# A change to a kernel

A Trainium2 kernel in raw Bass. Each change is traced through the code before it is run; then its result is given, and at the end why.

## The inputs

From the reference program:

~~~python
kernel_name = 'mk_xattn_ffn_d1_seqx_r8_9e6e47'
~~~

The reference program's inputs, by name, type and shape:

~~~text
x: float32 [16, 128, 256]
fside_S2_0: float32 [128]
ctx_2048: float32 [16, 128, 256]
L0_xattn_k: float32 [16, 256]
L0_ffn_Wg: float32 [16, 256]
L0_ffn_W1: float32 [16, 176, 256]
L0_ffn_W3: float32 [16, 176, 256]
L0_ffn_W2: float32 [16, 256, 176]
L0_ffn_Ws1: float32 [352, 256]
L0_ffn_Ws3: float32 [352, 256]
L0_ffn_Ws2: float32 [256, 352]
~~~

## The kernel

This version passes the check below. Parts that the changes do not touch are left out, as marked.

~~~python
from contextlib import ExitStack
import numpy as np
import concourse.bass as bass
from concourse import mybir
ALU = mybir.AluOpType
ACT = mybir.ActivationFunctionType
AX_X = mybir.AxisListType.X
F32 = mybir.dt.float32
BF16 = mybir.dt.bfloat16
I32 = mybir.dt.int32
U32 = mybir.dt.uint32
P = 128
B, D, L = 16, 128, 256
H, C = 16, 8
HH = H // 2
UNITS = B * D // P
LB = L // P
KV = HH * P
EPS = 1e-5
E, TOPK, G = 16, 4, 4
GE = E // G
TOP_G = 2
INTER = 176
HI = INTER // 2
NSH = 2
TOK = B * D
REGION = TOK + P
TILES = TOK * TOPK // P + E // 2
MIXED0, MIXED = 16, E // 2
HALF = P // 2
ROW = L + 2 * E
SW = NSH * INTER
CHUNKS = tuple((c, min(P, SW - c)) for c in range(0, SW, P))
GT = 4
GROUPS = UNITS // GT
TB = GT
BATCHES = UNITS // TB
ROUTE0 = 6
WARM_UP = 22
WARM_ON = 10
DEPTH = 4
LIVE = TILES
LATE = 8
W13, W2 = LB * 2 * INTER, 2 * L
LAST_SPAN = (6, 7, 8, 9)
PAIRS = UNITS // 2 - 2
SPANS = tuple((2 * i, 2) for i in range(PAIRS)) + tuple((u, 1) for u in range(2 * PAIRS, UNITS))
PACED = 8
ROUND = float(3 << 22)
def build(nc, x_d, ctx_d, ctxt_d, ctxr_d, toep_d, bias_d, wg_d, experts_d, ws13_d, ws2_d, out_d):
    rows_d = nc.dram_tensor("rows_scratch", ((E + 1) * REGION, ROW), F32, kind="Internal").ap()
    y_d = nc.dram_tensor("y_scratch", (TOPK * TOK + 2 * E * P, L), F32, kind="Internal").ap()
    with ExitStack() as ctx:
        def sb(name, shape, dt=F32):
            return ctx.enter_context(nc.sbuf_tensor(name, shape, dt))
        def sem(name):
            return ctx.enter_context(nc.semaphore(name))
        heads_ps = [ctx.enter_context(nc.psum_tensor(f"heads{i}", [P, 1024], F32)) for i in range(2)]
        bank = [heads_ps[i // 2][:, i % 2 * 512:(i % 2 + 1) * 512] for i in range(4)]
        bank += [ctx.enter_context(nc.psum_tensor(f"bank{i}", [P, 512], F32)) for i in range(4, 8)]
# ... lines 61 to 87 left out
        before = sb("before", [P, P], BF16)
# ... lines 89 to 100 left out
        slot_i = sb("slot_i", [P, UNITS, TOPK], I32)
        tile_e = sb("tile_e", [1, TILES], I32)
        tile_need = sb("tile_need", [1, 2], I32)
        other_e = sb("other_e", [1, MIXED], I32)
# ... lines 105 to 109 left out
        NE = TB * E
        SMALL = 160
        tmp = sb("route_tmp", [P, 13 * NE + SMALL])
        UE = UNITS * E
# ... lines 114 to 118 left out
        def carve(n):
            cut[0] += n
            return tf[:, cut[0] - n:cut[0]]
# ... lines 122 to 124 left out
        hid = [carve(INTER) for _ in range(2)]
        hid_tr = [carve(2 * P)[0:HI, :].rearrange("p (b n) -> p b n", b=2) for _ in range(2)]
        y_sb = [carve(L) for _ in range(DEPTH)]
        picked = carve(2 * DEPTH).rearrange("p (b i) -> p b i", i=2)
# ... lines 129 to 134 left out
        PAIR = 2 * TOPK * L
# ... lines 136 to 141 left out
                     + [kv_flat[:, i * (W13 + W2):(i + 1) * (W13 + W2)] for i in range(3)]
                     + [rows[:].rearrange("p u r -> p (u r)")[:, 0:W13 + W2]])
        other_w13 = [mem[:, 0:W13].rearrange("p (b n) -> p b n", b=LB) for mem in other_mem]
        other_w2 = [mem[0:HI, W13:W13 + W2].rearrange("p (c n) -> p c n", c=2) for mem in other_mem]
        unit_sum = [bank[6 + i][:, 0:L] for i in range(2)]
        y_ps = [mem[:, :].rearrange("p (h l) -> p h l", l=L) for mem in heads_ps]
        o_ps = bank[4][:, 0:L]
        g_ps = bank[5][:, 0:L]
        tr_ps = bank[6][:, 0:L].rearrange("p (b n) -> p b n", b=LB)
        xn_ps = bank[7][:, 0:L].rearrange("p (b n) -> p b n", b=LB)
        logit_ps = bank[7][:, 256:256 + E]
        map_ps = [bank[7][0:1, at:at + TILES] for at in range(0, 5 * TILES, TILES)]
        rank_ps = [bank[i][:, at:at + NE].rearrange("p (t e) -> p t e", e=E) for i, at in
                   ((5, 256), (5, 256), (6, 0), (6, NE))]
        count_ps = bank[6][:, 256:256 + UNITS * E].rearrange("p (t e) -> p t e", e=E)
        up_ps = [bank[i][:, 0:2 * INTER] for i in (0, 1)]
        ht_ps = [bank[i][0:HI, 0:2 * P].rearrange("p (b n) -> p b n", b=2) for i in (2, 3)]
        dn_ps = [bank[i][:, 0:L] for i in (4, 5)]
        xt_ps = [bank[i][:, 0:L].rearrange("p (b n) -> p b n", b=LB) for i in (6, 7)]
        wait_taken = sem("wait_taken")
        toep_in = [sem(f"toep_in{n}") for n in range(4)]
        bias_in, wg_in, wsh_in, w_in = sem("bias_in"), sem("wg_in"), sem("wsh_in"), sem("w_in")
        x_in = [sem(f"x_in{n}") for n in range(5)]
        ctr_in, cn_in, cr_in = ([sem(f"{n}{q}") for q in range(2)] for n in ("ctx_tr_in", "ctx_n_in", "ctx_rep_in"))
        const = sem("const")
        skipw_ready, sums_ready = sem("skipw_ready"), sem("sums_ready")
        m1, q1, e1, p1, b1 = sem("mean1"), sem("square1"), sem("vareps1"), sem("rstd1"), sem("shift1")
        v_ready, vc_ready, vt_ps = sem("v_ready"), sem("vc_ready"), sem("vt_ps")
        kv_ready, kv_even = sem("kv_ready"), sem("kv_even")
        conv_done, prod_ready, even_done, sum_done = sem("conv_done"), sem("prod_ready"), sem("even_done"), sem("sum_done")
        g_done, skip_ready, xa_ready, resid_ready = sem("g_done"), sem("skip_ready"), sem("xa_ready"), sem("resid_ready")
        m2, q2, e2, p2, b2 = sem("mean2"), sem("square2"), sem("vareps2"), sem("rstd2"), sem("shift2")
        row_ready, xt_done, xnt_all = sem("row_ready"), sem("xt_done"), sem("xnt_all")
        logits_done, logits_ready = sem("logits_done"), sem("logits_ready")
        r = sem("route_step")
        counted, pad_ready, owners_ready, map_done = sem("counted"), sem("pad_ready"), sem("owners_ready"), sem("map_done")
        mx_sub, exp_done, sel_ready, rank_done, slots_ready, map_ready, placed = (
            sem("mx_sub"), sem("exp_done"), sem("sel_ready"), sem("rank_done"), sem("slots_ready"), sem("map_ready"), sem("placed"))
        scattered, padded = sem("scattered"), sem("padded")
        s_up, s_silu, s_hid, s_down = sem("shared_up"), sem("shared_silu"), sem("shared_hid"), sem("shared_down")
        rows_in = [sem(f"rows_in{b}") for b in range(DEPTH)]
        xtr_ps, xtr_ready, up_done, silu_done, hid_ready, ht_done, htr_ready, dn_done = (
            sem("xtr_ps"), sem("xtr_ready"), sem("up_done"), sem("silu_done"), sem("hid_ready"), sem("ht_done"),
            sem("htr_ready"), sem("dn_done"))
        taken, dest_ready, z_added, y_ready = sem("taken"), sem("dest_ready"), sem("z_added"), sem("y_ready")
        y_sent = [sem(f"y_sent{b}") for b in range(DEPTH)]
        late_in = [sem(f"late_in{j}") for j in range(LATE)]
        sends_ready, unit_ps, unit_ready = sem("sends_ready"), sem("unit_ps"), sem("unit_ready")
        ten_in = sem("ten_in")
        back_in, last_in = sem("back_in"), [sem(f"last_in{i}") for i in range(4)]
        other_in = [sem(f"other_in{g}") for g in range(MIXED)]
        others_in = [sem(f"others_in{b}") for b in range(DEPTH)]
        added, finished = sem("added"), sem("finished")
        out_sent = sem("out_sent")
        block = ctx.enter_context(nc.Block())
        def v_forward(q):
            part = v[:, q, :]
            return bass.AP(part.tensor, part.offset + P - 1, [list(part.ap[0]), [P, LB], [-1, P]])
        def at_least(eng, s, n):
            if isinstance(n, int) and n <= 0:
                return
            eng.wait_ge(s, n)
        def part(eng):
            eng.sem_inc(wait_taken, 1)
        def routed(eng, step, until):
            for t in range(2 * DEPTH):
                step(t, t % DEPTH, t // DEPTH)
            for t in range(2 * DEPTH, until):
                step(t, t % DEPTH, t // DEPTH)
            static = LIVE - LATE - DEPTH
            with eng.Fori(until // DEPTH, static // DEPTH) as it:
                for b in range(DEPTH):
                    step(it * DEPTH + b, b, it)
            for t in range(static, LIVE):
                step(t, t % DEPTH, t // DEPTH)
        def is_late(t):
            return isinstance(t, int) and t >= LIVE - LATE
        def rows_of(t, b):
            return rows[:, UNITS - LIVE + t, :] if is_late(t) else xg[b]
        def rows_landed(eng, t, b, before):
            if is_late(t):
                eng.wait_ge(late_in[t - LIVE + LATE], 16)
            else:
                eng.wait_ge(rows_in[b], before * 16 + 16)
        def is_mixed(t):
            return isinstance(t, int) and MIXED0 <= t < MIXED0 + MIXED
        C_IDENT, C_SUM, C_BLOCKS, C_ALL = 4, 5, 8, 21
        @block.sync
        def _(sp):
            def load_x(lo, hi, landed):
                sp.dma_start(resid[:, lo:hi, :], x_d[lo:hi].rearrange("u p l -> p u l")).then_inc(landed, 16)
            def load_tr(u):
                if u >= 2:
                    sp.wait_ge(kv_ready, u - 1)
                sp.dma_start(ctx_tr[:, u % 2, :, :].rearrange("p b n -> p (b n)"), ctxt_d[u]).then_inc(ctr_in[u % 2], 16)
            def load_n(u):
                if u >= 2:
                    sp.wait_ge(skip_ready, u - 1)
                    sp.wait_ge(vc_ready, u - 1)
                sp.dma_start(ctx_n[:, u % 2, :], ctx_d[u]).then_inc(cn_in[u % 2], 16)
            def load_rep(u):
                if u >= 2:
                    sp.wait_ge(prod_ready, (u - 1) * 2)
                sp.dma_start(ctx_rep[:, u % 2, :, :].rearrange("p h l -> p (h l)"), ctxr_d[u]).then_inc(cr_in[u % 2], 16)
            def load_expert(e, landed):
                sp.dma_start(experts[:, bass.ds(e, 1), :], experts_d[:, bass.ds(e, 1), :]).then_inc(landed, 16)
            def load_toep(q):
                for part in range(2):
                    h = q * HH + part * HH // 2
                    sp.dma_start(toep[:, h:h + HH // 2, :], toep_d[:, h:h + HH // 2, :]).then_inc(toep_in[2 * q + part], 16)
# ... lines 252 to 278 left out
            for e in range(E):
                at = sp.value_load(pad_at[0:1, e:e + 1], min_val=0, max_val=E * REGION)
                sp.dma_start(rows_d[bass.ds(at, P)], pad_row[:, 0, :]).then_inc(padded, 16)
            sp.wait_ge(map_ready, 1)
            sp.wait_ge(padded, 16 * (E + 1))
            def gather(t, b, before):
                if not (isinstance(t, int) and t < DEPTH):
                    sp.wait_ge(xtr_ps, t - (DEPTH - 1))
                    sp.wait_ge(taken, t - (DEPTH - 1))
                at = sp.value_load(tile_row[0:1, bass.ds(t, 1)], min_val=0, max_val=E * REGION)
                if isinstance(t, int) and t in (0, DEPTH):
                    need = sp.value_load(tile_need[0:1, t // DEPTH:t // DEPTH + 1], min_val=16 * TOPK * PACED, max_val=16 * TOPK * UNITS)
                    sp.wait_ge(scattered, need)
                if is_mixed(t):
                    sp.dma_start(xg[b][0:HALF], rows_d[bass.ds(at, HALF)]).then_inc(rows_in[b], 16)
                    also = sp.value_load(other_row[0:1, t - MIXED0:t - MIXED0 + 1], min_val=0, max_val=E * REGION + HALF)
                    sp.dma_start(xg[b][HALF:P], rows_d[bass.ds(also, HALF)]).then_inc(others_in[b], 16)
                else:
                    sp.dma_start(xg[b], rows_d[bass.ds(at, P)]).then_inc(rows_in[b], 16)
            def load_other(g):
                if g < 4:
                    sp.wait_ge(s_up, GROUPS * len(CHUNKS))
                elif g < 7:
                    sp.wait_ge(s_down, UNITS)
                e = sp.value_load(other_e[0:1, g:g + 1], min_val=0, max_val=E - 1)
                sp.dma_start(other_mem[g], experts_d[:, bass.ds(e, 1), :].rearrange("p a n -> p (a n)")).then_inc(other_in[g], 16)
            y_v = y_d[0:TOPK * TOK].rearrange("(u p k) l -> p u (k l)", k=TOPK, p=P)
            def sends_of(i, b):
                return sp.value_load(tile_row[0:1, bass.ds(i * DEPTH + (TILES + b), 1)],
                                     min_val=16, max_val=16 * (LIVE // DEPTH))
            def read_back(i, u0, units, into, signal, sends=None):
                if sends is None:
                    sends = [sends_of(i, b) for b in range(DEPTH)]
                for b in range(DEPTH):
                    sp.wait_ge(y_sent[b], sends[b])
                sp.dma_start(into.rearrange("p k u l -> p u (k l)"), y_v[:, bass.ds(u0, units), :]).then_inc(signal, 16)
            def send_out(u0, units):
                sp.dma_start(out_d[bass.ds(u0, units)].rearrange("u p l -> p u l"), resid[:, bass.ds(u0, units), :]
                             ).then_inc(out_sent, 16)
            def store(i, u0, units):
                sp.wait_ge(finished, i + 1)
                send_out(u0, units)
            def gathers(m, lo, hi):
                for j in range(lo, hi):
                    gather(m * 8 + j, j % DEPTH, m * 2 + j // DEPTH)
            def late_gather(j):
                t = LIVE - LATE + j
                at = sp.value_load(tile_row[0:1, t:t + 1], min_val=0, max_val=E * REGION)
                sp.dma_start(rows[:, UNITS - LATE + j, :], rows_d[bass.ds(at, P)]).then_inc(late_in[j], 16)
            others_at = {5: (0,), 7: (1,), 8: (2,), 9: (3,), 10: (4,), 11: (5,), 13: (6,), 14: (7,)}
            late_at = {25: 0, 27: 1, 29: 2, 31: 3}
            for m in range(4):
                for j in range(8):
                    t = m * 8 + j
                    gathers(m, j, j + 1)
                    if t == 2 * DEPTH - 1:
                        sp.wait_ge(scattered, 16 * TOPK * UNITS)
                    for g in others_at.get(t, ()):
                        load_other(g)
                    if t in late_at:
                        late_gather(late_at[t])
            for b in range(DEPTH):
                gathers(4, b, b + 1)
            sp.wait_ge(sends_ready, 1)
            read_back(0, 0, 2, back, back_in)
            for b in range(DEPTH):
                gathers(4, DEPTH + b, DEPTH + b + 1)
                late_gather(DEPTH + b)
            def round_of(m):
                sends = []
                for b in range(DEPTH):
                    gathers(m, b, b + 1)
                    sends.append(sends_of(m - 4, b))
                store(m - 5, m * 2 - 10, 2)
                read_back(m - 4, m * 2 - 8, 2, back, back_in, sends)
                gathers(m, DEPTH, 2 * DEPTH)
            with sp.Fori(5, 8) as m:
                round_of(m)
            sends = [sends_of(4, b) for b in range(DEPTH)]
            store(3, 6, 2)
            read_back(4, 8, 2, back, back_in, sends)
            read_back(5, 10, 2, back_ten, ten_in)
            sends = {i: [sends_of(i, b) for b in range(DEPTH)] for i in LAST_SPAN}
            for i in range(4):
                read_back(LAST_SPAN[i], 12 + i, 1, back_last[i], last_in[i], sends[LAST_SPAN[i]])
            store(4, 8, 2)
            store(5, 10, 2)
            for i in range(4):
                if i % 2 == 0:
                    sp.wait_ge(unit_ready, i // 2 + 1)
                    send_out(12 + i, 1)
                else:
                    store(6 + i // 2, 12 + i, 1)
            sp.wait_ge(out_sent, 16 * 10)
            for b in range(DEPTH):
                sp.wait_ge(y_sent[b], 16 * ((LIVE - 1 - b) // DEPTH + 1))
        @block.scalar
        def _(act):
            def moments(x, ln, u, m, sq, e):
                nc.scalar.activation(spread[:], x, ACT.Identity, scale=-1.0 / L, accum_out=ln[:, u, 0:1]).then_inc(m, 1)
                act.wait_ge(m, u + 1)
                nc.scalar.activation(spread[:], x, ACT.Square, bias=ln[:, u, 0:1], accum_out=ln[:, u, 1:2]
                                     ).then_inc(sq, 1)
                act.wait_ge(sq, u + 1)
                nc.scalar.activation(ln[:, u, 2:3], ln[:, u, 1:2], ACT.Identity, scale=1.0 / L, bias=eps[:]
                                     ).then_inc(e, 1)
            def moments1(u):
                act.wait_ge(x_in[0 if u < 2 else 1 if u < 4 else u // 4 + 1], 16)
                moments(resid[:, u, :], ln1, u, m1, q1, e1)
            def moments2(u):
                act.wait_ge(resid_ready, u + 1)
                moments(resid[:, u, :], ln2, u, m2, q2, e2)
            def shift1(u):
                act.wait_ge(p1, u + 1)
                nc.scalar.activation(ln1[:, u, 4:5], ln1[:, u, 0:1], ACT.Identity, scale=ln1[:, u, 3:4]).then_inc(b1, 1)
            def shift2(u):
                act.wait_ge(p2, u + 1)
                nc.scalar.activation(ln2[:, u, 4:5], ln2[:, u, 0:1], ACT.Identity, scale=ln2[:, u, 3:4]).then_inc(b2, 1)
            def norm1(u):
                act.wait_ge(b1, u + 1)
                if u >= 2:
                    act.wait_ge(vt_ps, u - 1)
                    act.wait_ge(vc_ready, u - 1)
                nc.scalar.activation(v_forward(u % 2), resid[:, u, :].rearrange("p (b n) -> p b n", b=LB), ACT.Identity,
                                     bias=ln1[:, u, 4:5], scale=ln1[:, u, 3:4]).then_inc(v_ready, 1)
            def norm2(u):
                act.wait_ge(b2, u + 1)
                nc.scalar.activation(rows[:, u, 0:L], resid[:, u, :], ACT.Identity,
                                     bias=ln2[:, u, 4:5], scale=ln2[:, u, 3:4]).then_inc(row_ready, 1)
            def copy_xn(u):
                act.wait_ge(xt_done, u + 1)
                nc.scalar.activation(xn_tr_all[:, u, :, :], xn_ps, ACT.Copy).then_inc(xnt_all, 1)
            def copy_logits(u):
                act.wait_ge(logits_done, u + 1)
                nc.scalar.activation(logits[:, u, :], logit_ps, ACT.Copy).then_inc(logits_ready, 1)
            def exponentials(b):
                act.wait_ge(mx_sub, b + 1)
                nc.scalar.activation(tmp[:, NE:2 * NE], tmp[:, 0:NE], ACT.Exp).then_inc(exp_done, 1)
# ... lines 417 to 439 left out
            def src_tr(w, p):
                if not (isinstance(w, int) and w < 2):
                    act.wait_ge(up_done, w - 1)
                act.wait_ge(xtr_ps, w + 1)
                nc.scalar.activation(x_tr[p], xt_ps[p], ACT.Copy).then_inc(xtr_ready, 1)
            def silu(w, p):
                act.wait_ge(up_done, w + 1)
                if not (isinstance(w, int) and w < 2):
                    act.wait_ge(hid_ready, w - 1)
                nc.scalar.activation(act1[p], up_ps[p][:, 0:INTER], ACT.Silu).then_inc(silu_done, 1)
            def store_y(t, p, b, before):
                act.wait_ge(dn_done, t + 1)
                at_least(act, y_sent[b], before * 16)
                nc.scalar.activation(y_sb[b], dn_ps[p], ACT.Copy).then_inc(y_ready, 1)
            def silu_shared(s):
                rows_c = CHUNKS[s % len(CHUNKS)][1]
                act.wait_ge(s_up, s + 1)
                if s >= 2:
                    act.wait_ge(s_hid, s - 1)
                nc.scalar.activation(act_s[s % 2][0:rows_c, :], bank[2 * (s % 2)][0:rows_c, :], ACT.Silu
                                     ).then_inc(s_silu, 1)
# ... lines 461 to 479 left out
            def routed_step(t, b, before):
                p = b % 2
                silu(t, p)
                if not (isinstance(t, int) and t == LIVE - 1):
                    src_tr(t + 1, 1 - p)
                if not (isinstance(t, int) and t == 0):
                    store_y(t - 1, 1 - p, (b - 1) % DEPTH, before if b >= 1 else before - 1)
            routed(act, routed_step, 2 * DEPTH)
            store_y(LIVE - 1, (LIVE - 1) % 2, (LIVE - 1) % DEPTH, (LIVE - 1) // DEPTH)
            for i in range(2):
                act.wait_ge(unit_ps, i + 1)
                nc.scalar.activation(resid[:, 12 + 2 * i, :], unit_sum[i], ACT.Copy).then_inc(unit_ready, 1)
        @block.gpsimd
        def _(pool):
            n = [0]
            def done(ins):
                n[0] += 1
                ins.then_inc(const, 1)
                pool.wait_ge(const, n[0])
# ... lines 499 to 510 left out
            def rstd1(u):
                pool.wait_ge(e1, u + 1)
                nc.gpsimd.tensor_tensor(ln1[:, u, 3:4], ln1[:, u, 2:3], neg_half[:], ALU.pow).then_inc(p1, 1)
            def rstd2(u):
                pool.wait_ge(e2, u + 1)
                nc.gpsimd.tensor_tensor(ln2[:, u, 3:4], ln2[:, u, 2:3], neg_half[:], ALU.pow).then_inc(p2, 1)
            def v_ctx(u):
                pool.wait_ge(v_ready, u + 1)
                if u >= 2:
                    pool.wait_ge(g_done, u - 1)
                pool.wait_ge(cn_in[u % 2], 16 * (u // 2 + 1))
                nc.gpsimd.tensor_tensor(vc[:, u % 2, :].rearrange("p (b n) -> p b n", b=LB), v_forward(u % 2),
                                        ctx_n[:, u % 2, :].rearrange("p (b n) -> p b n", b=LB), ALU.mult
                                        ).then_inc(vc_ready, 1)
            def x_work(u):
                pool.wait_ge(xa_ready, u + 1)
                pool.wait_ge(skip_ready, u + 1)
                nc.gpsimd.tensor_tensor(resid[:, u, :], resid[:, u, :], skip[:, u % 2, :], ALU.add
                                        ).then_inc(resid_ready, 1)
            def scatter(u, choices):
                pool.wait_ge(slots_ready, u // TB + 1)
                pool.wait_ge(placed, u // TB + 1)
                pool.wait_ge(row_ready, u + 1)
                for k in choices:
                    pool.indirect_dma_start(
                        rows_d, bass.IndirectOffsetOnAxis(ap=slot_i[:, u, k:k + 1].bitcast(U32), axis=0),
                        rows[:, u, :], None).then_inc(scattered, 16)
            def routing_constants():
# ... lines 539 to 580 left out
            def send(t, b):
                pool.wait_ge(y_ready, t + 1)
                pool.wait_ge(dest_ready, t + 1)
                part(pool)
                pool.indirect_dma_start(
                    y_d, bass.IndirectOffsetOnAxis(ap=dest_i[b][:, 0:1].bitcast(U32), axis=0),
                    y_sb[b], None,
                    bounds_check=TOPK * TOK - 1, oob_is_err=False).then_inc(y_sent[b], 16)
            with pool.Fori(0, LIVE // DEPTH) as it:
                for b in range(DEPTH):
                    send(it * DEPTH + b, b)
        @block.vector
        def _(dve):
# ... lines 594 to 616 left out
            def product(u, par):
                dve.wait_ge(conv_done, 2 * u + par + 1)
                if par == 0:
                    dve.wait_ge(cr_in[u % 2], 16 * (u // 2 + 1))
                if u >= 1:
                    dve.wait_ge(sum_done if par else even_done, u)
                nc.vector.tensor_tensor(prod[:, par, :, :], y_ps[par], ctx_rep[:, u % 2, par::2, :],
                                        ALU.mult).then_inc(prod_ready, 1)
            def add_x(u):
                dve.wait_ge(sum_done, u + 1)
                nc.vector.tensor_tensor(resid[:, u, :], o_ps, resid[:, u, :], ALU.add).then_inc(xa_ready, 1)
            def skip_term(u):
                dve.wait_ge(g_done, u + 1)
                if u >= 2:
                    dve.wait_ge(resid_ready, u - 1)
                nc.vector.tensor_tensor(skip[:, u % 2, :], g_ps, ctx_n[:, u % 2, :], ALU.mult).then_inc(skip_ready, 1)
# ... lines 633 to 645 left out
            def then(ins):
                n[0] += 1
                ins.then_inc(r, 1)
                dve.wait_ge(r, n[0])
            def flat(i):
                return tmp[:, i * NE:(i + 1) * NE]
            def te(i):
                return flat(i).rearrange("p (t e) -> p t e", e=E)
            def tgg(i):
                return flat(i).rearrange("p (t g o) -> p t g o", g=G, o=G)
            def small(at, width):
                return tmp[:, 13 * NE + at:13 * NE + at + width]
            onehot = tmp[:, 9 * NE:13 * NE].rearrange("p (t k e) -> p t k e", t=TB, k=TOPK)
            wide = tmp[:, 4 * NE:8 * NE]
            def tiles_of(b):
                return slice(b * TB, (b + 1) * TB)
            def less_max(b):
                lg = logits[:, tiles_of(b), :]
                mx = small(0, TB)
                dve.wait_ge(logits_ready, (b + 1) * TB)
                then(nc.vector.tensor_reduce(mx, lg, AX_X, ALU.max))
                nc.vector.tensor_tensor(te(0), lg, mx.unsqueeze(2).to_broadcast([P, TB, E]),
                                        ALU.subtract).then_inc(mx_sub, 1)
            def scores(b):
                total, part_of = small(TB, TB), small(2 * TB, TB)
                dve.wait_ge(exp_done, b + 1)
                then(nc.vector.tensor_reduce(total, te(1), AX_X, ALU.add))
                then(nc.vector.reciprocal(part_of, total))
                then(nc.vector.tensor_tensor(te(3), te(1), part_of.unsqueeze(2).to_broadcast([P, TB, E]),
                                             ALU.mult))
# ... lines 676 to 687 left out
            def keep_groups(b):
                rank, top = small(64, TB * G), small(96, TB * G)
                then(nc.vector.tensor_reduce(rank, flat(5).rearrange("p (n o) -> p n o", o=G), AX_X, ALU.add))
                then(nc.vector.tensor_scalar(top, rank, TOP_G - 0.5, None, ALU.is_lt))
                kept = top.unsqueeze(2).to_broadcast([P, TB * G, GE])
                ng = lambda i: flat(i).rearrange("p (n i) -> p n i", i=GE)
                then(nc.vector.tensor_tensor(ng(4), ng(3), kept, ALU.mult))
                then(nc.vector.scalar_tensor_tensor(ng(5), kept, -1.0, ng(4), ALU.add, ALU.add))
            def choose(b):
                for t in range(TB):
                    last = nc.vector.max(top8[:, t, :], te(5)[:, t, :])
                then(last)
                for t in range(TB):
                    last = nc.vector.max_index(top_i[:, t, :], top8[:, t, :], te(5)[:, t, :])
                then(last)
            def choices(b):
                idx_f = small(128, TB * TOPK).rearrange("p (t k) -> p t k", k=TOPK)
                then(nc.vector.tensor_copy(idx_f, top_i[:, :, 0:TOPK]))
                then(nc.vector.tensor_tensor(onehot, idx_f.unsqueeze(3).to_broadcast([P, TB, TOPK, E]),
                                             io_e[:].unsqueeze(1).unsqueeze(1).to_broadcast([P, TB, TOPK, E]),
                                             ALU.is_equal))
            def marks(b):
                nc.vector.tensor_reduce(sel_bf[:, tiles_of(b), :], onehot.rearrange("p t k e -> p t e k"), AX_X, ALU.max
                                        ).then_inc(sel_ready, 1)
# ... lines 712 to 721 left out
            def slot_of_expert(b):
                dve.wait_ge(rank_done, b + 1)
                then(nc.vector.tensor_tensor(te(2), rank_ps[b],
                                             io_reg[:].unsqueeze(1).to_broadcast([P, TB, E]), ALU.add))
# ... lines 726 to 742 left out
            def in_units(m):
                return m.rearrange("p e u -> p u e")
# ... lines 745 to 764 left out
            def one_row(m):
                return m.rearrange("p u e -> p (u e)")
            def tile_places():
                nc.vector.tensor_tensor_scan(one_row(place_of), go_on[:, 1:2].to_broadcast([P, UE]), one_row(starts), -1.0,
                                             ALU.mult, ALU.add)
                then(nc.vector.tensor_tensor_scan(one_row(alone_of), go_on[:, 1:2].to_broadcast([P, UE]), one_row(alone), 0.0,
                                                  ALU.mult, ALU.add))
# ... lines 772 to 824 left out
            def last_places():
                for to, of in ((full_to, place_of), (alone_to, alone_of)):
                    nc.vector.tensor_copy(to[:, 0:PAIRS], of[0:1, 1:2 * PAIRS:2, E - 1])
                    last = nc.vector.tensor_copy(to[:, PAIRS:], of[0:1, 2 * PAIRS:UNITS, E - 1])
                then(last)
# ... lines 830 to 840 left out
            def last_counts():
                then(nc.vector.tensor_scalar(left, after, 1.0 / DEPTH, ROUND, ALU.mult, ALU.add))
                then(nc.vector.tensor_scalar(left, left, ROUND, float(DEPTH), ALU.subtract, ALU.mult))
                then(nc.vector.tensor_tensor(after, left, after, ALU.is_gt))
                then(nc.vector.scalar_tensor_tensor(left, after, -1.0 * DEPTH, left, ALU.mult, ALU.add))
                nc.vector.tensor_scalar(tile_row[:, TILES:].rearrange("p (i b) -> p i b", b=DEPTH), left, 16.0 / DEPTH, None,
                                        ALU.mult).then_inc(sends_ready, 1)
            def tile_map():
                dve.wait_ge(map_done, 1)
                last_of = past[:, 0:2]
                then(nc.vector.tensor_reduce(last_of, map_ps[2][:, 0:2 * DEPTH].rearrange("p (i b) -> p i b", b=DEPTH), AX_X,
                                             ALU.max))
                nc.vector.tensor_copy(tile_e[:], map_ps[0])
                some = slice(MIXED0, MIXED0 + MIXED)
                nc.vector.tensor_copy(other_e[:], map_ps[3][:, some])
                then(nc.vector.tensor_scalar(other_row[:], map_ps[4][:, some], float(E * REGION), None, ALU.add))
                nc.vector.tensor_scalar(tile_need[:], last_of, 1.0, 16.0 * TOPK, ALU.add, ALU.mult)
                nc.vector.tensor_scalar(tile_row[:, 0:TILES], map_ps[1], float(E * REGION), None, ALU.add).then_inc(map_ready, 1)
            for u in range(UNITS):
                b, stage = (u - ROUTE0) // TB, (u - ROUTE0) % TB
                if b >= 0 and stage == 0:
                    if b >= 1:
                        places(b - 1)
                    less_max(b)
                if b >= 0 and stage == 1:
                    scores(b)
                if b >= 0 and stage == 2:
                    keep_groups(b)
                    choose(b)
                if b >= 0 and stage == 3:
                    choices(b)
                    marks(b)
                product(u, 0)
                if u >= 1:
                    add_x(u - 1)
                if b >= 0 and stage == 3:
                    dve.wait_ge(g_done, u + 1)
                    slot_of_expert(b)
                if u + 1 < UNITS:
                    kv_blocks(u + 1)
                skip_term(u)
                if b >= 0 and stage == 1:
                    groups(b)
                if b >= 0 and stage == 3:
                    slots(b)
                product(u, 1)
            def hidden(t, p, b):
                dve.wait_ge(silu_done, t + 1)
                if not (isinstance(t, int) and t < 2):
                    dve.wait_ge(ht_done, t - 1)
                dve.wait_ge(taken, t + 1)
                nc.vector.scalar_tensor_tensor(hid[p], act1[p], picked[:, b, 0:1], up_ps[p][:, INTER:],
                                               ALU.mult, ALU.mult).then_inc(hid_ready, 1)
            def copy_h(w, p):
                dve.wait_ge(ht_done, w + 1)
                if not (isinstance(w, int) and w < 2):
                    dve.wait_ge(dn_done, w - 1)
                nc.vector.tensor_copy(hid_tr[p], ht_ps[p]).then_inc(htr_ready, 1)
            def hidden_shared(s):
                g, c = divmod(s, len(CHUNKS))
                rows_c = CHUNKS[c][1]
                dve.wait_ge(s_silu, s + 1)
                if g >= 2:
                    dve.wait_ge(s_down, GT * (g - 1))
                nc.vector.tensor_tensor(hid_s[g % 2][0:rows_c, c, :], act_s[s % 2][0:rows_c, :],
                                        bank[2 * (s % 2) + 1][0:rows_c, :], ALU.mult).then_inc(s_hid, 1)
            def add_z(u):
                dve.wait_ge(s_down, u + 1)
                nc.vector.tensor_tensor(resid[:, u, :], dn_ps[u % 2], resid[:, u, :], ALU.add).then_inc(z_added, 1)
            def take(t, b, before):
                src = rows_of(t, b)
                rows_landed(dve, t, b, before)
                if not (isinstance(t, int) and t < DEPTH):
                    dve.wait_ge(dest_ready, t + (1 - DEPTH))
                e = dve.value_load(tile_e[0:1, bass.ds(t, 1)], min_val=0, max_val=E - 1)
                gates = src[:, L:].rearrange("p (i e) -> p i e", e=E)
                if is_mixed(t):
                    dve.wait_ge(others_in[b], (t - MIXED0) // DEPTH * 16 + 16)
                    nc.vector.tensor_copy(picked[0:HALF, b, :].unsqueeze(2), gates[0:HALF, :, bass.ds(e, 1)])
                    e = dve.value_load(other_e[0:1, t - MIXED0:t - MIXED0 + 1], min_val=0, max_val=E - 1)
                    nc.vector.tensor_copy(picked[HALF:P, b, :].unsqueeze(2), gates[HALF:P, :, bass.ds(e, 1)]).then_inc(taken, 1)
                else:
                    nc.vector.tensor_copy(picked[:, b, :].unsqueeze(2), gates[:, :, bass.ds(e, 1)]).then_inc(taken, 1)
            def place(t, b, before):
                at_least(dve, y_sent[b], before * 16)
                nc.vector.tensor_copy(dest_i[b][:, 0:1], picked[:, b, 1:2]).then_inc(dest_ready, 1)
            add_x(UNITS - 1)
            hidden_shared(0)
            keep_groups(2)
            choose(2)
            choices(2)
            marks(2)
            hidden_shared(1)
            places(2)
            hidden_shared(2)
            slot_of_expert(2)
            slots(2)
            less_max(3)
            hidden_shared(3)
            add_z(0)
            add_z(1)
            scores(3)
# ... lines 943 to 980 left out
            def routed_step(t, b, before):
                take(t, b, before)
                if not (isinstance(t, int) and t == 0):
                    copy_h(t - 1, 1 - b % 2)
                hidden(t, b % 2, b)
                if isinstance(t, int) and t < 2:
                    add_z(UNITS - 2 + t)
                place(t, b, before)
# ... lines 989 to 999 left out
            def add_pair(i, u0, step):
                if step == 0:
                    dve.wait_ge(back_in, i * 16 + 16)
                add_part(i, resid[:, bass.ds(u0, 2), :], back, step)
            def add_ten():
                dve.wait_ge(ten_in, 16)
                for step in range(TOPK):
                    add_part(5, resid[:, 10:12, :], back_ten, step)
            def add_last(i):
                dve.wait_ge(last_in[i], 16)
                for step in range(TOPK):
                    add_part(6 + i // 2, resid[:, 12 + i:13 + i, :], back_last[i], step)
            def steps(m, lo, hi, pair=None, u0=None):
                for j in range(lo, hi):
                    routed_step(m * 8 + j, j % DEPTH, m * 2 + j // DEPTH)
                    if isinstance(m, int) and m == 0 and j in (2, 4):
                        (last_needs if j == 2 else last_counts)()
                    if pair is not None and 3 <= j <= 6:
                        add_pair(pair, u0, j - 3)
            for m in range(4):
# ... lines 1020 to 1022 left out
            steps(8, 0, 8, 4, 8)
            copy_h(LIVE - 1, (LIVE - 1) % 2)
            add_ten()
            add_last(1)
            add_last(3)
        @block.tensor
        def _(pe):
            def transpose_v(u):
                pe.wait_ge(v_ready, u + 1)
                if u >= 1:
                    pe.wait_ge(kv_ready, u)
                for blk in range(LB):
                    last = nc.tensor.transpose(tr_ps[:, blk, :], v[:, u % 2, blk * P:(blk + 1) * P], ident[:])
                last.then_inc(vt_ps, 1)
# ... lines 1037 to 1067 left out
            def skip_sum(u):
                if u == 0:
                    pe.wait_ge(skipw_ready, 2)
                pe.wait_ge(vc_ready, u + 1)
                if u >= 1:
                    pe.wait_ge(skip_ready, u)
                nc.tensor.matmul(g_ps, skip_w[:, u % 2, :], vc[:, u % 2, :], start=True, stop=True).then_inc(g_done, 1)
            def transpose_xn(u):
                pe.wait_ge(row_ready, u + 1)
                if u >= 1:
                    pe.wait_ge(xnt_all, u)
                    pe.wait_ge(logits_ready, u)
                for blk in range(LB):
                    last = nc.tensor.transpose(xn_ps[:, blk, :], rows[:, u, blk * P:(blk + 1) * P], ident[:])
                last.then_inc(xt_done, 1)
# ... lines 1083 to 1089 left out
                last.then_inc(logits_done, 1)
            def ranks(b):
                lo, hi = b * TB, (b + 1) * TB
                pe.wait_ge(sel_ready, b + 1)
                if b < 2:
                    pe.wait_ge(skip_ready, ROUTE0 + TB * b + 3)
                else:
                    pe.wait_ge(kv_ready, UNITS)
                nc.tensor.matmul(rank_ps[b], before[:], sel_bf[:, lo:hi, :], start=True, stop=False)
                for t in range(hi - 1):
                    to = max(t + 1, lo)
                    last = nc.tensor.matmul(rank_ps[b][:, to - lo:, :], ones[:],
                                            sel_bf[:, t:t + 1, :].to_broadcast([P, hi - to, E]),
                                            start=False, stop=t == hi - 2)
                last.then_inc(rank_done, 1)
            pe.wait_ge(const, C_IDENT)
            for _ in range(WARM_UP):
                nc.tensor.transpose(y_ps[1][:, 0, 0:P], ident[:], ident[:])
            transpose_v(0)
            for _ in range(WARM_ON):
                nc.tensor.transpose(y_ps[1][:, 0, 0:P], ident[:], ident[:])
            for u in range(UNITS):
                convolve(u, 0)
                if u >= 1:
                    sums(u - 1, 0)
                    sums(u - 1, 1)
                if u >= ROUTE0 and (u - ROUTE0) % TB == 3:
                    ranks((u - ROUTE0) // TB)
                skip_sum(u)
                if u + 1 < UNITS:
                    transpose_v(u + 1)
                if u >= 2:
                    transpose_xn(u - 2)
                convolve(u, 1)
                if u >= 2:
                    router(u - 2)
            expert_of = [pe.alloc_register(f"expert_of{b}") for b in range(DEPTH)]
            def up_w(e, blk):
                at = blk * 2 * INTER
                return experts[:, bass.ds(e, 1), at:at + 2 * INTER].rearrange("p a n -> p (a n)")
            def down_w(e, c):
                at = W13 + c * L
                return experts[0:HI, bass.ds(e, 1), at:at + L].rearrange("p a n -> p (a n)")
            def up(t, p, b):
                pe.reg_load(expert_of[b], tile_e[0:1, bass.ds(t, 1)])
                e = pe.snap(expert_of[b], min_val=0, max_val=E - 1)
                if not (isinstance(t, int) and t < 2):
                    pe.wait_ge(hid_ready, t - 1)
                pe.wait_ge(xtr_ready, t + 1)
                if is_mixed(t):
                    g = t - MIXED0
                    pe.wait_ge(other_in[g], 16)
                    for blk in range(LB):
                        if blk == 1:
                            turn_h(t - 1, 1 - p)
                        nc.tensor.matmul(up_ps[p][0:HALF], x_tr[p][:, blk, 0:HALF],
                                         up_w(e, blk),
                                         start=blk == 0, stop=blk == LB - 1)
                        last = nc.tensor.matmul(up_ps[p][HALF:P], x_tr[p][:, blk, HALF:P], other_w13[g][:, blk, :],
                                                start=blk == 0, stop=blk == LB - 1)
                    last.then_inc(up_done, 1)
                    return
                for blk in range(LB):
                    if blk == 1 and not (isinstance(t, int) and t == 0):
                        turn_h(t - 1, 1 - p)
                    last = nc.tensor.matmul(up_ps[p], x_tr[p][:, blk, :],
                                            up_w(e, blk),
                                            start=blk == 0, stop=blk == LB - 1)
                last.then_inc(up_done, 1)
            def turn_h(w, p):
                pe.wait_ge(hid_ready, w + 1)
                if not (isinstance(w, int) and w < 2):
                    pe.wait_ge(htr_ready, w - 1)
                for c in range(2):
                    last = nc.tensor.transpose(ht_ps[p][:, c, :], hid[p][:, c * HI:(c + 1) * HI], ident[:])
                last.then_inc(ht_done, 1)
            def turn_x(t, p, b, before):
                src = rows_of(t, b)
                rows_landed(pe, t, b, before)
                if is_mixed(t):
                    pe.wait_ge(others_in[b], (t - MIXED0) // DEPTH * 16 + 16)
                if not (isinstance(t, int) and t < 2):
                    pe.wait_ge(xtr_ready, t - 1)
                for blk in range(LB):
                    last = nc.tensor.transpose(xt_ps[p][:, blk, :], src[:, blk * P:(blk + 1) * P], ident[:])
                last.then_inc(xtr_ps, 1)
            def tile_lists():
                pe.wait_ge(owners_ready, 1)
                pe.wait_ge(logits_ready, UNITS)
                pe.wait_ge(xnt_all, UNITS)
                for i in range(5):
                    last = nc.tensor.transpose(map_ps[i], tmp[0:TILES, 8 + i:9 + i], ident[0:TILES, 0:TILES])
                last.then_inc(map_done, 1)
            def up_shared(s, half=None):
                g, c = divmod(s, len(CHUNKS))
                c0, rows_c = CHUNKS[c]
                if s >= 2:
                    pe.wait_ge(s_hid, s - 1)
                pe.wait_ge(xnt_all, GT * (g + 1))
                for w in (range(2) if half is None else (half,)):
                    for blk in range(LB):
                        last = nc.tensor.matmul(
                            bank[2 * (s % 2) + w][0:rows_c, :].rearrange("p (u n) -> p u n", u=GT),
                            ws13[:, blk, w, c0:c0 + rows_c], xn_tr_all[:, GT * g:GT * (g + 1), blk, :],
                            start=blk == 0, stop=blk == LB - 1)
                if half != 0:
                    last.then_inc(s_up, 1)
            def down_shared(u):
                g, i = divmod(u, GT)
                pe.wait_ge(s_hid, len(CHUNKS) * (g + 1))
                if u >= 2:
                    pe.wait_ge(z_added, u - 1)
                for c, (_, rows_c) in enumerate(CHUNKS):
                    last = nc.tensor.matmul(dn_ps[u % 2], hid_s[g % 2][0:rows_c, c, i * P:(i + 1) * P],
                                            ws2[0:rows_c, c, :], start=c == 0, stop=c == len(CHUNKS) - 1)
                last.then_inc(s_down, 1)
            def down(t, p, b):
                e = pe.snap(expert_of[b], min_val=0, max_val=E - 1)
                if not (isinstance(t, int) and t < 2):
                    pe.wait_ge(y_ready, t - 1)
                pe.wait_ge(htr_ready, t + 1)
                if is_mixed(t):
                    for c in range(2):
                        nc.tensor.matmul(dn_ps[p][0:HALF], hid_tr[p][:, c, 0:HALF],
                                         down_w(e, c),
                                         start=c == 0, stop=c == 1)
                        last = nc.tensor.matmul(dn_ps[p][HALF:P], hid_tr[p][:, c, HALF:P], other_w2[t - MIXED0][:, c, :],
                                                start=c == 0, stop=c == 1)
                    last.then_inc(dn_done, 1)
                    return
                for c in range(2):
                    last = nc.tensor.matmul(dn_ps[p], hid_tr[p][:, c, :],
                                            down_w(e, c),
                                            start=c == 0, stop=c == 1)
                last.then_inc(dn_done, 1)
            pe.wait_ge(wsh_in, 48)
            sums(UNITS - 1, 0)
            up_shared(0, 0)
            sums(UNITS - 1, 1)
            up_shared(0, 1)
            transpose_xn(UNITS - 2)
            up_shared(1)
            router(UNITS - 2)
            up_shared(2, 0)
            transpose_xn(UNITS - 1)
            up_shared(2, 1)
            ranks(2)
            router(UNITS - 1)
            up_shared(3)
            pe.wait_ge(xa_ready, UNITS)
            pe.wait_ge(skip_ready, UNITS)
            for s in range(4, GROUPS * len(CHUNKS) + 1):
                g, c = divmod(s - 1, len(CHUNKS))
                last_up = s == GROUPS * len(CHUNKS) - 1
                if last_up:
                    up_shared(s)
                    tile_lists()
                if c < 2:
                    down_shared(GT * (g - 1) + 2 * c)
                    down_shared(GT * (g - 1) + 2 * c + 1)
                if s == 6:
                    ranks(3)
                    nc.tensor.matmul(count_ps, ones[:], sel_bf[:], start=True, stop=True).then_inc(counted, 1)
                if s < GROUPS * len(CHUNKS) and not last_up:
                    up_shared(s)
            down_shared(UNITS - 4)
            down_shared(UNITS - 3)
            pe.wait_ge(w_in, 16 * E)
            pe.wait_ge(map_ready, 1)
            turn_x(0, 0, 0, 0)
            down_shared(UNITS - 2)
            def routed_step(t, b, before):
                p = b % 2
                up(t, p, b)
                if not (isinstance(t, int) and t == LIVE - 1):
                    turn_x(t + 1, 1 - p, (b + 1) % DEPTH, before + 1 if b == DEPTH - 1 else before)
                if isinstance(t, int) and t == 0:
                    down_shared(UNITS - 1)
                else:
                    if isinstance(t, int) and t < 3:
                        pe.wait_ge(z_added, UNITS - 2 + t)
                    down(t - 1, 1 - p, (b - 1) % DEPTH)
            routed(pe, routed_step, MIXED0 + MIXED + DEPTH)
            turn_h(LIVE - 1, (LIVE - 1) % 2)
            down(LIVE - 1, (LIVE - 1) % 2, (LIVE - 1) % DEPTH)
            pe.wait_ge(xtr_ready, LIVE)
            for i in range(2):
                pe.wait_ge(last_in[2 * i], 16)
                nc.tensor.matmul(unit_sum[i], ident[:], resid[:, 12 + 2 * i, :], start=True, stop=False)
                for k in range(TOPK):
                    last = nc.tensor.matmul(unit_sum[i], ident[:], back_last[2 * i][:, k, 0, :], start=False, stop=k == TOPK - 1)
                last.then_inc(unit_ps, 1)
def kernel(x, fside_S2_0, ctx_2048, L0_xattn_k, L0_ffn_Wg, L0_ffn_W1, L0_ffn_W3, L0_ffn_W2, L0_ffn_Ws1, L0_ffn_Ws3,
           L0_ffn_Ws2):
    import concourse.bacc as bacc
    from concourse.bass_utils import run_bass_kernel_spmd
    def tiles(a):
        a = np.asarray(a).reshape(B // 2, 2, 2, HH, C, L).transpose(0, 2, 3, 1, 4, 5)
        return a.reshape(UNITS, P, L)
    ctx_u = tiles(ctx_2048)
    ctx_g = np.asarray(ctx_2048).reshape(B // 2, 2, 2, HH, C, L).transpose(0, 2, 1, 4, 3, 5)
    up_w = np.concatenate([np.asarray(L0_ffn_W1), np.asarray(L0_ffn_W3)], axis=1)
    up_s = np.stack([np.asarray(L0_ffn_Ws1), np.asarray(L0_ffn_Ws3)])
    arrays = {
        "x_in": tiles(x),
        "ctx_in": ctx_u,
        "ctxt_in": ctx_u.reshape(UNITS, P, LB, P)[:, :, :, ::-1].transpose(0, 3, 2, 1).reshape(UNITS, P, L),
        "ctxr_in": np.repeat(ctx_g.reshape(UNITS, 2 * C, HH * L), C, axis=1),
        "toep_in": np.lib.stride_tricks.sliding_window_view(
            np.pad(np.asarray(L0_xattn_k), ((0, 0), (P - 1, 0))), L, axis=1).transpose(1, 0, 2),
        "bias_in": np.repeat(np.asarray(fside_S2_0).reshape(2, HH, 1, C), 2, axis=2).reshape(2, P).T,
        "wg_in": np.asarray(L0_ffn_Wg).T.reshape(LB, P, E).transpose(1, 0, 2),
        "experts_in": np.concatenate([
            up_w.reshape(E, 2 * INTER, LB, P).transpose(3, 0, 2, 1).reshape(P, E, W13),
            np.pad(np.asarray(L0_ffn_W2).reshape(E, L, 2, HI).transpose(3, 0, 2, 1).reshape(HI, E, W2),
                   ((0, P - HI), (0, 0), (0, 0)))], axis=2),
        "ws13_in": up_s.reshape(2, SW, LB, P).transpose(3, 2, 0, 1),
        "ws2_in": np.asarray(L0_ffn_Ws2).T,
    }
    arrays = {n: np.ascontiguousarray(a) for n, a in arrays.items()}
    nc = bacc.Bacc("TRN2", target_bir_lowering=False, num_devices=1, dynamic_dma_scratch_size=8192)
    ins = [nc.dram_tensor(n, a.shape, mybir.dt.from_np(a.dtype), kind="ExternalInput").ap() for n, a in arrays.items()]
    out = nc.dram_tensor("out", (UNITS, P, L), F32, kind="ExternalOutput").ap()
# ... lines 1313 to 1317 left out
~~~

## The check

Each version is built for the chip and then run in the instruction-level simulator with its race detector on. The run must end, and the outputs must be finite and agree with the reference within bounds. A version can fail by a data race, a semaphore race, a deadlock, NaN or inf, wrong values, a read of memory that it has not written, or a refusal by the build. The simulator fills memory that was never written with NaN and refuses most reads of bytes that still belong to an earlier tile. The race detector takes semaphore waits and drains, with what follows from them, as order. Queue order serves between TensorE's matmuls and transposes, except in the row-tile case below; on another engine it does not order a compute instruction's write after an earlier compute instruction's read, whatever the distance. It also counts as data races, when nothing orders them, two engines on one PSUM bank and 32-partition quadrant, reads included; two matmuls from different row tiles of one tiling mode into one bank and quadrant; and two Pool instructions in which different Q7 cores both read or both write the same 16 partitions, the cores being counted from each operand's start partition. A wait on an engine's compute instruction covers its earlier compute instructions. Most reads of SBUF or PSUM bytes last written under another tensor's name are refused, padding included.

## Change 1, to the kernel above

~~~diff
--- before.py
+++ after.py
@@ -183,6 +183,7 @@
         xtr_ps, xtr_ready, up_done, silu_done, hid_ready, ht_done, htr_ready, dn_done = (
             sem("xtr_ps"), sem("xtr_ready"), sem("up_done"), sem("silu_done"), sem("hid_ready"), sem("ht_done"),
             sem("htr_ready"), sem("dn_done"))
+        htr_half = sem("htr_half")
         taken, dest_ready, z_added, y_ready = sem("taken"), sem("dest_ready"), sem("z_added"), sem("y_ready")
         y_sent = [sem(f"y_sent{b}") for b in range(DEPTH)]
         late_in = [sem(f"late_in{j}") for j in range(LATE)]
@@ -361,7 +362,8 @@
             sends = {i: [sends_of(i, b) for b in range(DEPTH)] for i in LAST_SPAN}
             for i in range(4):
                 read_back(LAST_SPAN[i], 12 + i, 1, back_last[i], last_in[i], sends[LAST_SPAN[i]])
-            store(4, 8, 2)
+                if i == 0:
+                    store(4, 8, 2)
             store(5, 10, 2)
             for i in range(4):
                 if i % 2 == 0:
@@ -895,7 +897,8 @@
                 dve.wait_ge(ht_done, w + 1)
                 if not (isinstance(w, int) and w < 2):
                     dve.wait_ge(dn_done, w - 1)
-                nc.vector.tensor_copy(hid_tr[p], ht_ps[p]).then_inc(htr_ready, 1)
+                nc.vector.tensor_copy(hid_tr[p][:, 0, :], ht_ps[p][:, 0, :]).then_inc(htr_half, 1)
+                nc.vector.tensor_copy(hid_tr[p][:, 1, :], ht_ps[p][:, 1, :]).then_inc(htr_ready, 1)
             def hidden_shared(s):
                 g, c = divmod(s, len(CHUNKS))
                 rows_c = CHUNKS[c][1]
@@ -1131,7 +1134,8 @@
                 at = W13 + c * L
                 return experts[0:HI, bass.ds(e, 1), at:at + L].rearrange("p a n -> p (a n)")
             def up(t, p, b):
-                pe.reg_load(expert_of[b], tile_e[0:1, bass.ds(t, 1)])
+                if isinstance(t, int) and t == 0:
+                    pe.reg_load(expert_of[b], tile_e[0:1, bass.ds(t, 1)])
                 e = pe.snap(expert_of[b], min_val=0, max_val=E - 1)
                 if not (isinstance(t, int) and t < 2):
                     pe.wait_ge(hid_ready, t - 1)
@@ -1207,9 +1211,11 @@
                 e = pe.snap(expert_of[b], min_val=0, max_val=E - 1)
                 if not (isinstance(t, int) and t < 2):
                     pe.wait_ge(y_ready, t - 1)
-                pe.wait_ge(htr_ready, t + 1)
+                pe.wait_ge(htr_half, t + 1)
                 if is_mixed(t):
                     for c in range(2):
+                        if c == 1:
+                            pe.wait_ge(htr_ready, t + 1)
                         nc.tensor.matmul(dn_ps[p][0:HALF], hid_tr[p][:, c, 0:HALF],
                                          down_w(e, c),
                                          start=c == 0, stop=c == 1)
@@ -1218,6 +1224,8 @@
                     last.then_inc(dn_done, 1)
                     return
                 for c in range(2):
+                    if c == 1:
+                        pe.wait_ge(htr_ready, t + 1)
                     last = nc.tensor.matmul(dn_ps[p], hid_tr[p][:, c, :],
                                             down_w(e, c),
                                             start=c == 0, stop=c == 1)
@@ -1263,6 +1271,8 @@
                 up(t, p, b)
                 if not (isinstance(t, int) and t == LIVE - 1):
                     turn_x(t + 1, 1 - p, (b + 1) % DEPTH, before + 1 if b == DEPTH - 1 else before)
+                if not (isinstance(t, int) and t == LIVE - 1):
+                    pe.reg_load(expert_of[(b + 1) % DEPTH], tile_e[0:1, bass.ds(t + 1, 1)])
                 if isinstance(t, int) and t == 0:
                     down_shared(UNITS - 1)
                 else:
~~~

### Trace

1. The diff, hunk by hunk.
 - New semaphore `htr_half`.
 - SP: `store(4, 8, 2)` moves from after all four last read_backs to directly after the i=0 one. It touches `finished`, resid[8:10], `out_sent`.
 - DVE `copy_h`: one copy bank 2/3 -> hid_tr[p] becomes two, column block 0 (`htr_half`) and block 1 (`htr_ready`).
 - PE `up`: reg_load of `expert_of[b]` remains only for t == 0.
 - PE `down`: waits `htr_half` t+1 at the top and `htr_ready` t+1 before c == 1, in the mixed and the plain branch.
 - PE `routed_step`: loads `expert_of[(b + 1) % DEPTH]` from tile_e[t+1] after turn_x, before down(t-1), unless t == LIVE-1.

2. Constants. TOK = 2048, TILES = 64 + 8 = 72 = LIVE. Mixed tiles are 16..23. PE's `routed` runs t 0..27 in Python, then Fori(7, 15) gives t 28..59, then 60..71. Summing the printed semaphores gives about 121 before and 122 after, against the 256 on the core in the Trainium skill's overview, of which some are reserved.

3. Does each up(t) find its own expert? Step 0: up(0) loads slot 0 from tile_e[0], then the step loads slot 1 from tile_e[1]. Step 1: up(1) snaps slot 1, then slot 2 gets tile_e[2]. Step 27 (b=3) loads slot 0 from tile_e[28]; the loop's first up(28), b=0, snaps slot 0. Inside, it=7, b=3 is t=31 and loads slot 0 from index 32, used by it=8, b=0. The last loop step, t=59, loads slot 0 from 60, used by the static step 60. Step 70 loads slot 3 from 71; step 71 loads nothing. Index 72 is never reached. Every tile is served.

4. Can the earlier load clobber a register that down still needs? Step t writes slot (t+1)%4 and then down(t-1) snaps slot (t-1)%4; these differ by 2 mod 4. The overwritten slot held t-3, whose down ran in step t-2 on the same stream. The final down(71) reads slot 3, loaded at step 70. Each snap follows the write in program order, and a snap of a slot loaded in the previous loop trip already occurs in down at b=0. The stale-value concern about registers applies to values not snapped; both readers snap afresh.

5. Is tile_e written before these reads? `tile_map` writes `tile_e[:]` on DVE and a later compute instruction increments `map_ready`; PE has `pe.wait_ge(map_ready, 1)` before turn_x(0), and a wait on an engine's compute instruction covers its earlier compute instructions. No printed line writes tile_e again. The load depends on nothing inside the routed loop, so moving it ahead loses no needed wait.

6. copy_h RAW. down(w) c=0 reads hid_tr[p][:, 0, :], written by the first copy with `htr_half` w+1. c=1 reads block 1 after `htr_ready` w+1. The mixed branch reads blocks 0 and 1 in both halves of the columns, still split by c, and the wait stands before both c=1 matmuls. Counts: each of 72 copy_h calls adds one to each; the last pair is copy_h(71), giving 72, and down(71) waits 72. Only DVE increments either, in order.

7. WAR on hid_tr[p]. Both copies sit after `dn_done` w-1, meaning down(w-2), incremented on its last matmul. For w=2 that is dn_done >= 1, down(0) complete. Closed for both blocks.

8. PSUM banks. The second copy still reads bank 2+p while PE may run down(w) c=0. That matmul writes dn_ps[p], bank 4+p: no shared bank. Could PE reach turn_h into bank 2+p meanwhile? turn_h(w+2) waits `htr_ready` w+1, the second copy, which covers the first. turn_h(w+1) writes the other bank, as before. Closed.

9. dn_ps[p] is now written earlier. Its prior reader is ACT's store_y(t-2), closed by `y_ready` t-1; for t=0, step 1 waits z_added 15, covering unit 14 from bank 4; for t=1, step 2 waits z_added 16, covering unit 15 from bank 5. Neither relied on `htr_ready`. start=True at c=0 and accumulation at c=1 keep the same quadrants, and only a wait lies between; nothing else from PE enters bank 4+p there, so the written bits of the group survive.

10. Operands: `[0:HI, 128]` float32 slices of PSUM into SBUF, block 1 starting 512 bytes on; element-aligned, within one bank, one PSUM input. Legal on VectorE. The two copies write disjoint bytes, so no order between them is needed.

11. SP store move: does waiting `finished` 5 earlier form a cycle? Pair 4 is added in `steps(8, 0, 8, 4, 8)`, at t = 67..70, and waits back_in 80. Issued reads into back: i=0, i=1,2,3 in the Fori, i=4: five, 80. add_part is left out, but store(i) waiting i+1 matches its order of pairs.
 The steps to 70 need rows: gathers reach t=63 in round 7, late ones 64..71 are all issued in m=4. PE's `last_in` waits and ACT's unit copies come after routed work; DVE's ten_in and last_in waits come after copy_h(71). Pool sends need only y_ready and dest_ready. So finished 5 needs none of read_backs 7..9. No cycle.

12. Does the moved send read or disturb anything? resid[8:10] is guarded by the same finished 5. Read-backs for i=1..3 into back_last only start later; their y_sent values were loaded before and those waits remain. back_last[1..3] buffers therefore gain order and lose none. out_sent totals: stores 0..5 plus four singles, 10 sends, 160, matching the final wait. store(5) waits finished 6 from add_ten, whose ten_in DMA is issued before; add_last(1) and (3) come later on DVE and need last_in[1], [3], issued before store(5). Closed.

13. Weighing. No fault survives. The riskiest new access is the c=0 matmul reading hid_tr block 0 while DVE still copies block 1; it is closed by `htr_half` at t+1 and by `pe.wait_ge(htr_ready, t + 1)` ahead of c == 1. The register prefetch holds at the loop edges by step 3. The remaining doubt lies in the builder's handling of registers across the loop edge, already used by down. The forecast is a pass.

Verdict before the run: it passes the check (chance of passing: 90 in 100).

### Result

The version passed the check.

## Why change 1 passed

A near version failed with a data race:

~~~text
PsumBankConflict: PSUM bank conflict (core 0): DVE READ(heads1) and the earlier PE WRITE(heads1) both use PSUM bank 2, partitions 0-31, and nothing orders them: the earlier instruction is PE instruction #679 and engine DVE is only synchronized with PE instructions through #678.
Prior Instruction I-6577 :  PE Matmult out=[dt.float32@heads1_set+128:[[1024, 88], [1, 128]]] in=[dt.float32@ident_set:[[128, 128], [1, 128]], dt.float32@toep_set+2104:[[4096, 128], [1, 88]]] start_tensor_calc=True stop_tensor_calc=True is_transpose=True tile_size=(128, 128) tile_position=(0, 0)  update:S[ht_done]++1
[cut]
~~~

From that version to this one:

~~~diff
--- before.py
+++ after.py
@@ -184,5 +184,5 @@
             sem("xtr_ps"), sem("xtr_ready"), sem("up_done"), sem("silu_done"), sem("hid_ready"), sem("ht_done"),
             sem("htr_ready"), sem("dn_done"))
-        ht_half, htr_half = sem("ht_half"), sem("htr_half")
+        htr_half = sem("htr_half")
         taken, dest_ready, z_added, y_ready = sem("taken"), sem("dest_ready"), sem("z_added"), sem("y_ready")
         y_sent = [sem(f"y_sent{b}") for b in range(DEPTH)]
@@ -895,9 +895,8 @@
                                                ALU.mult, ALU.mult).then_inc(hid_ready, 1)
             def copy_h(w, p):
-                dve.wait_ge(ht_half, w + 1)
+                dve.wait_ge(ht_done, w + 1)
                 if not (isinstance(w, int) and w < 2):
                     dve.wait_ge(dn_done, w - 1)
                 nc.vector.tensor_copy(hid_tr[p][:, 0, :], ht_ps[p][:, 0, :]).then_inc(htr_half, 1)
-                dve.wait_ge(ht_done, w + 1)
                 nc.vector.tensor_copy(hid_tr[p][:, 1, :], ht_ps[p][:, 1, :]).then_inc(htr_ready, 1)
             def hidden_shared(s):
@@ -1168,6 +1167,4 @@
                 for c in range(2):
                     last = nc.tensor.transpose(ht_ps[p][:, c, :], hid[p][:, c * HI:(c + 1) * HI], ident[:])
-                    if c == 0:
-                        last.then_inc(ht_half, 1)
                 last.then_inc(ht_done, 1)
             def turn_x(t, p, b, before):
~~~

The easiest place to break is the first half copy. `ht_ps[p]` keeps both 128-column blocks in one PSUM bank, and `turn_h` fills them with two transposes. `copy_h` keeps `dve.wait_ge(ht_done, w + 1)` ahead of both copies, and `ht_done` is raised only by the c=1 transpose, so PE has finished with that bank.

The near version waited on `ht_half` there, raised by the c=0 transpose. Its message names a DVE read of `heads1`, bank 2, against PE instruction #679, whose output is `heads1_set+128`, 88 partitions by 128, with `update:S[ht_done]++1`: the c=1 transpose for p=0. DVE was synchronized only through #678, likely the c=0 transpose; the read is likely the first half copy. The bytes are disjoint, but the message's rule is per bank and partitions. The Trainium skill's PSUM page says the same: guard by bank × quadrant, not by address.

On the output side the split is safe. `down` reads block 0 of SBUF `hid_tr[p]` after `htr_half`, block 1 after `htr_ready`, and writes bank 4 or 5. The next `turn_h` into the same bank waits for `htr_ready`, the second copy. The prefetched expert register is written two slots away from the one `down` reads, and the moved store needs no later read-back.

On a chip. No chip run of this version is shown, and a pass in the simulator leaves that open.

The trace in hindsight. The forecast was right. Steps 3, 4, 6, 8 and 11 carry it: register slots, split waits, banks and the moved store.

Step 11 is false in "late ones 64..71 are all issued in m=4": `late_at` issues 64..67 in round m=3, after the gathers of tiles 25, 27, 29 and 31; only 68..71 are issued in m=4. The conclusion stands, since all are issued before the moved store.

Step 8 tested a later `turn_h` against the second copy but not the same tile's c=1 transpose against the first copy, and no step names the retained `ht_done` wait that closes it.

The result settles step 13's doubt about registers across the loop edge, in the simulator. Step 11's order of pairs and step 12's `finished` counts rested on the left-out `add_part`.

To carry over. When a PSUM evacuation is split into parts to let a consumer start sooner, check that the first part's read still waits for the last TensorE write into that bank and quadrant, even if the columns are disjoint.
